# A change to a kernel

A Trainium2 kernel in raw Bass. Each change is traced through the code before it is run; then its result is given, and at the end why.

## The inputs

From the reference program:

~~~python
kernel_name = 'mk_cond_resid_d4_seqx_r4_44df15'
~~~

The reference program's inputs, by name, type and shape:

~~~text
x: float32 [8, 512, 256]
cond_1024: float32 [8, 256]
L0_cond_Wx: float32 [256, 256]
L0_cond_Wh: float32 [256, 256]
L0_cond_b: float32 [256]
L1_cond_Wx: float32 [256, 1024]
L1_cond_Wh: float32 [256, 1024]
L1_cond_b: float32 [1024]
L2_cond_w_q: float32 [256, 256]
L2_cond_b_q: float32 [256]
L2_cond_w_k: float32 [256, 256]
L2_cond_b_k: float32 [256]
L2_cond_w_v: float32 [256, 256]
L2_cond_b_v: float32 [256]
L2_cond_w_o: float32 [256, 256]
L2_cond_b_o: float32 [256]
L2_cond_w_f1: float32 [256, 1024]
L2_cond_b_f1: float32 [1024]
L2_cond_w_f2: float32 [1024, 256]
L2_cond_b_f2: float32 [256]
L2_cond_w_ada: float32 [256, 1536]
L2_cond_b_ada: float32 [1536]
L3_cond_gate_w: float32 [768, 4]
L3_cond_gate_b: float32 [4]
L3_cond_time_w: float32 [256, 8]
L3_cond_time_b: float32 [8]
L3_cond_ew1: float32 [4, 256, 1024]
L3_cond_eb1: float32 [4, 1024]
L3_cond_ew2: float32 [4, 1024, 256]
L3_cond_eb2: float32 [4, 256]
L3_cond_sw1: float32 [256, 1024]
L3_cond_sb1: float32 [1024]
L3_cond_sw2: float32 [1024, 256]
L3_cond_sb2: float32 [256]
~~~

## The kernel

This version passes the check below. Parts that the changes do not touch are left out, as marked.

~~~python
import itertools
import math
from contextlib import ExitStack
import numpy as np
import concourse.bass as bass
from concourse import mybir
fp32 = mybir.dt.float32
fp16 = mybir.dt.float16
bf16 = mybir.dt.bfloat16
u32 = mybir.dt.uint32
ALU = mybir.AluOpType
ACT = mybir.ActivationFunctionType
AX = mybir.AxisListType
P = 128
NB, T, D = 8, 512, 256
KC = D // P
CH = 16
NCH = T // CH
H, HD = 16, 16
FF = 1024
FC = FF // P
E, TOPK = 4, 2
NQ = T // P
# ... lines 24 to 27 left out
TO_HEADS = beta(HD / 2, 0.5) / beta(D / 2, 0.5)
FROM_HEADS = 1.0 / TO_HEADS
# ... lines 30 to 36 stand in the diff
    def at(self, round_, n=None):
        return self.sem, round_ * self.per + (self.per if n is None else n)
# ... lines 39 to 45 left out
class Recurrence:
    LAG = 8
    SLOTS = T + LAG
    SIGNALS = ("FI", "G", "OR", "XX", "X1", "sFI", "tG", "sO", "tR", "tC", "bFI", "bG", "bOR", "fiT", "gT", "rT", "w", "c",
               "oT", "hL", "hR", "x1", "xx", "x2", "x_in_0", "x_in_1", "x_in_2", "ld_wx0", "ld_wh0", "ld_bias", "ld_r",
               "ld_h", "ld_lstm", "zeroed", "opened")
    def __init__(self, nc, ctx, mem):
        sb = lambda n, s, d=fp32: mem.enter_context(nc.sbuf_tensor(n, s, d))
        ps = lambda n, w: mem.enter_context(nc.psum_tensor(n, [P, 512], fp32))[:, 0:w]
        self.XX = [sb(f"XX_{c}", [P, KC, CH * 2 * NB]) for c in range(3)]
        self.x1, self.x2 = ([sb(f"{n}_{par}", [P, KC, CH * NB]) for par in range(2)] for n in ("x1c", "x2c"))
        self.wx, self.wh = sb("wx", [P, KC, 4, D + D // 4]), sb("wh", [P, KC, 4, D + D // 4])
        self.bias = sb("bias", [P, D + D // 4])
# ... lines 59 to 62 left out
        self.sO, self.oT = sb("sO", [P, 64]), sb("oT", [P, KC, 32])
# ... lines 64 to 67 left out
def recurrences(nc, R, F, A, W):
    sem, LAG, SLOTS, PIECES = R.sem, R.LAG, R.SLOTS, T // 4
# ... lines 70 to 86 left out
    with nc.Block() as block:
        @block.tensor
        def _(pe):
# ... lines 90 to 112 left out
            def inputs_of_group(g, bank, cols, seeded, raises=None):
# ... lines 114 to 117 left out
                pe.wait_ge(sem["x1"], q + 1)
# ... lines 119 to 162 left out
        def _(dve):
# ... lines 164 to 172 left out
            for i in range(SLOTS):
                g, s, n = i // 4, i % 4, i - LAG
                at_pair = 2 * NB * (i % 2)
                if lstm(i):
# ... lines 177 to 189 left out
                    dve.transpose(flat(R.oT), R.sO[:, :]).then_inc(sem["oT"], 1)
                    dve.wait_ge(sem["tC"], n + 1)
                    dve.wait_ge(sem["oT"], n + 1)
# ... lines 193 to 199 left out
                if s == 0 and 0 <= q < PIECES:
# ... lines 201 to 205 left out
                    dve.tensor_tensor(by_step(piece_of(R.x1, q)), halves(inputs(4 * q, 4))[:, :, :, 0, :], four_slots(4 * q, 0), ALU.add).then_inc(sem["x1"], 1)
# ... lines 207 to 211 left out
                if s == 3 and g >= FIRST:
# ... lines 213 to 217 left out
                    dve.tensor_tensor(by_step(piece_of(R.x2, q)), by_step(piece_of(R.x1, q)), four_slots(4 * g, 1), ALU.add).then_inc(sem["x2"], 1)
# ... lines 219 to 222 left out
        def _(act):
            act.dma_start(R.wh[:, :, :, R_], A["wh"][:, :, :, R_]).then_inc(sem["ld_wh0"], 16)
            act.dma_start(R.bias[:, :], A["bias"]).then_inc(sem["ld_bias"], 16)
# ... lines 226 to 228 left out
            def bias_of_pair(m):
                if m < PAIRS:
                    act.copy(R.psOR[m % 2], R.bias[:, O_R]).then_inc(sem["bOR"], 1)
            def bias_of_group(g, bank, cols, raises):
                if 0 <= g - FIRST < PIECES:
                    act.copy(bank[g % 2], R.bias[:, cols]).then_inc(sem[raises], 1)
# ... lines 235 to 241 left out
            for i in range(SLOTS):
# ... lines 243 to 263 left out
                else:
                    if lstm(i):
                        act.wait_ge(sem["oT"], n + 1)
# ... lines 267 to 300 left out
        sb = lambda n, s, d=fp32: ctx.enter_context(nc.sbuf_tensor(n, s, d))
# ... lines 302 to 314 left out
        self.I, self.I16 = sb("I", [P, P]), sb("I16", [P, P], fp16)
        self.of["I"] = self.I
        self.vt = sb("vt", [P, NQ, H, 2 * HD])
        self.ones, self.half, self.mhalf = sb("ones_", [P, P]), sb("half", [P, NQ * 4]), sb("mhalf", [P, NQ])
class AttentionInputs:
# ... lines 320 to 325 left out
        sb = lambda n, s: mem.enter_context(nc.sbuf_tensor(n, s, fp32))
# ... lines 327 to 335 left out
        self.st6, self.mv, self.S = sb("st6r", [P, 6]), sb("mvr", [P, 2]), sb("Sr", [P, 16])
# ... lines 337 to 344 left out
    def at(self, name, chunk, n=None):
        return self.sig[name].at(chunk, n)
# ... lines 347 to 459 left out
    def vector_engine(self, dve):
        C = self.vector
        n, m, d, k, nz, small, e, s1 = (self.S[:, i:i + 1] for i in (0, 1, 5, 6, 8, 9, 10, 13))
        def slot(i):
# ... lines 464 to 466 left out
            if i == 12:
                dve.wait_ge(self.mod_ps, 1)
                dve.tensor_tensor(self.mod[:, :], self.psA[0:NB, 0:2 * E], self.timeb[:, :], ALU.add).then_inc(self.mod_made, 1)
                dve.wait_ge(self.mod_made, 1)
                dve.tensor_scalar(self.mod[:, 0:E], self.mod[:, 0:E], 1.0, None, ALU.add).then_inc(self.mod_made, 1)
# ... lines 472 to 528 left out
    def gpsimd_engine(self, pool):
        W, C, S = self.W, self.gpsimd, self.S
        n, m, a, t, y, d, k, rn, nz, rstd, zz = (S[:, i:i + 1] for i in (0, 1, 2, 3, 4, 5, 6, 7, 8, 14, 15))
        half, mhalf = W.half[:, 0:1], W.mhalf[:, 0:1]
# ... lines 533 to 536 left out
        scaled = lambda out, x, c0, c1: link(pool.tensor_scalar(out, x, c0, c1, ALU.mult, ALU.add))
# ... lines 538 to 544 left out
        for c in range(NCH):
# ... lines 546 to 560 left out
            scaled(t, t, 1.0, -1.0)
# ... lines 562 to 565 left out
            scaled(y, t, 1.0 / 15.0, 1.0 / 13.0)
            for odd in (11.0, 9.0, 7.0, 5.0, 3.0, 1.0):
                scaled(y, y, t, 1.0 / odd)
# ... lines 569 to 573 left out
            scaled(t, t, 1.0, 1e-6)
            both(t, t, mhalf, ALU.pow)
# ... lines 576 to 583 left out
class Stage:
    SIGNALS = {
        "ada25_in": 16, "x_in": 16, "qkv_in": 16, "eb_in": 64, "ew1_in_0": 16, "ew1_in_1": 16, "ew2_in_0": 16, "ew2_in_1": 16, "out": 16,
        "splT_ps": 8, "scores": 32, "av": 16, "O_ps": 4, "tT_ps": KC, "wo_ps": 1,
        "zsT_ps": KC, "u_ps": FC, "ff_ps": 1, "utot_ps": 1, "x3T_ps": KC, "logits": 1, "b6_ps": 1, "eup": STEPS, "edown": STEPS,
        "log2": 1, "squares2": 1, "a_sq": 2, "w_sq": 2, "qkv_sq": NQ, "h_sqrt": 1,
        "hi": 2 * NQ, "splT_act": 3, "exps": 32, "tT_lo": 1, "tanh": 2, "xp": 2 * NQ, "zsT_lo": 1, "u": FC, "u_sq": FC, "x3T_lo": 1,
        "l_exp": 1, "hidden": STEPS, "y_act": 2 * NQ,
# ... lines 592 to 599 stand in the diff
        self.nc, self.W, self.modrow, self.gateb = nc, W.of, W.modrow, W.gateb
        self.PS = [mem.enter_context(nc.psum_tensor(f"bank{i}", [P, 2, 512], fp32)) for i in range(4)]
        self.ada25 = sb("ada25", [P, 4, D])
# ... lines 603 to 609 stand in the diff
        self.x1, self.z, self.w = sb("x1", [P, NQ, D]), sb("z", [P, NQ, D]), sb("w_", [P, NQ, D])
        self.zT = sb("zT", [P, KC, T])
        self.big = sb("big", [P, NQ * 3 * D])
        self.qkv = self.big[:, :].rearrange("p (q a h d) -> p q a h d", q=NQ, a=3, h=H)
        self.spl, self.splT = sb("spl", [P, 2, NQ, H, 4, HD], fp16), sb("splT", [P, 2, H // 2, T], fp16)
        self.vt, self.ones, self.half, self.mhalf, self.I16 = W.vt, W.ones, W.half, W.mhalf, W.I16
# ... lines 616 to 619 left out
        self.oT, self.O = halves[0].rearrange("p (g t) -> p g t", g=H // 4), halves[1].rearrange("p (q h d) -> p q h d", q=NQ, h=H)
        self.hsq = self.spl[:, :, :, :, :, :].rearrange("p a q h s d -> p (a q h s d)").bitcast(fp32)
        self.dump, self.dump_dve, self.uss = sb("dump", [P, 8, D]), sb("dump_dve", [P, D]), sb("uss", [P, T])[:, :]
        self.usq = self.splT[:, :, :, :].rearrange("p a h t -> p (a h t)").bitcast(fp32).rearrange("p (m t) -> p m t", m=FC)
        self.acc, self.S = sb("acc", [P, 8, NQ]), sb("S", [P, 25, NQ])
        self.norm2 = Norm(self.S, sb("mv2", [P, NQ, 2]), sb("st62", [P, NQ, 6]), self.acc[:, 0, :])
        self.hs = sb("hs", [P, 4, NQ, 3 * H])
        self.gin, self.gi, self.gr = sb("gin", [P, 3, KC]), sb("gi", [P, 3, KC]), sb("gr", [1, 64])
        self.gidx, self.g6, self.b6 = sb("gidx", [1, 8], u32), sb("g6", [1, 3 * TOPK]), sb("b6", [P, 3 * TOPK])
        self.wm = sb("wm", [P, TOPK, NQ])
        self.sig = {n: Signal(nc, ctx, "s_" + n, per) for n, per in self.SIGNALS.items()}
        self.chain, self.gate_chain = Chain(nc, ctx, "chain"), Chain(nc, ctx, "gate_chain")
    def bank(self, i):
        return self.PS[i // 2][:, i % 2, :]
    def sem(self, name):
        return self.sig[name].sem
    def expert(self, n):
        return (self.W["sw1"], self.W["sw2"], self.W["sb1"]) if n == 0 else (self.ew1[n - 1], self.ew2[n - 1], self.eb1[:, n - 1, :])
    def y_bank(self, q):
        return self.bank(6 + q // 2)[:, (q % 2) * D:(q % 2 + 1) * D]
def rounds():
    return [(b, b < NB, b > 0) for b in range(NB + 1)]
def tensor_round(pe, M, b, front, experts):
    e, bank, W, I = b - 1, M.bank, M.W, M.W["I"]
    at = lambda name, round_, n=None: M.sig[name].at(round_, n)
    def up(i):
        n, m = divmod(i, FC)
# ... lines 647 to 654 stand in the diff
            pe.wait_ge(*at(f"ew1_in_{n - 1}", e))
        for k in range(KC):
            last = pe.matmul(bank(4 + i % 2), M.expert(n)[0][:, k, m * P:(m + 1) * P], M.x3T[:, k, :], start=k == 0, stop=k == KC - 1)
        last.then_inc(M.sem("eup"), 1)
# ... lines 659 to 683 stand in the diff
            for k in range(KC):
                last = pe.transpose(bank(banks[k])[:, q * P:(q + 1) * P], src[:, q, k * P:(k + 1) * P], I[:, :])
                if q == NQ - 1:
                    last.then_inc(M.sem(done), 1)
# ... lines 688 to 692 left out
    def gate_logits(bk):
        pe.wait_ge(*at("gate_in", e))
        for n in range(3):
            for k in range(KC):
                last = pe.matmul(bank(bk)[0:1, 0:E], M.gi[:, n, k:k + 1], W["gate_w"][:, n * KC + k, :], start=(n, k) == (0, 0), stop=(n, k) == (2, KC - 1))
        last.then_inc(M.sem("logits"), 1)
# ... lines 699 to 714 stand in the diff
                    last = pe.transpose(v16[:, j * 512 + q * P:j * 512 + (q + 1) * P], src, M.I16[:, :])
            last.then_inc(M.sem("splT_ps"), 1)
    units = [(g, kc) for g in range(H // 4) for kc in range(NQ)]
    def scores(n):
        g, kc = units[n]
        for pr in range(2):
            if n:
                pe.wait_ge(*at("exps", b, 2 * (n - 1) + pr + 1))
            elif pr == 0:
                pe.wait_ge(*at("splT_dve", b))
                pe.wait_ge(*at("splT_act", b))
# ... lines 726 to 729 left out
    def values(n):
        g, kc = units[n]
        pe.wait_ge(*at("exps", b, 2 * n + 2))
# ... lines 733 to 739 stand in the diff
            last = pe.matmul(bank(4 + g % 2)[32 * j:32 * j + 32, :], M.vt[:, kc, 4 * g + j, :], M.pexp[:, n % 2, j, :],
                             start=kc == 0, stop=kc == NQ - 1, tile_position=(0, 32 * j))
        last.then_inc(M.sem("av"), 1)
    def back(g):
        pe.wait_ge(*at("oT", b, g + 1))
        if g == 1 and experts:
            pe.wait_ge(*at("b6", e))
        if g >= 2:
            pe.wait_ge(*at("O", b, g - 1))
# ... lines 749 to 780 stand in the diff
                back(g - 1)
# ... lines 782 to 793 stand in the diff
            for k in range(KC):
# ... lines 795 to 812 stand in the diff
        def second(m):
# ... lines 814 to 818 left out
        for m in range(FC):
# ... lines 820 to 822 left out
                last = pe.matmul(bank(m % 2), W["wf1"][:, k, m * P:(m + 1) * P], M.zT[:, k, :], start=k == 0, stop=k == KC - 1)
# ... lines 824 to 838 stand in the diff
    f3 = lambda t: t.rearrange("p a b -> p (a b)")
    C, Gc = M.chain, M.gate_chain
    up = lambda ins, name: ins.then_inc(M.sem(name), 1)
    G = lambda i, m=8: M.gr[:, 8 * i:8 * i + m]
# ... lines 843 to 847 left out
    def gate_input():
        for n, (lo, hi) in enumerate(SEGS):
            if n == 0:
                dve.wait_ge(*at("x3T_lo", e))
                dve.wait_ge(*at("x3T_hi", e))
            Gc.link(dve.tensor_reduce(M.gin[:, n, :], M.x3T[:, :, lo:hi], AX.X, ALU.add))
# ... lines 854 to 859 left out
        Gc.link(dve.tensor_scalar(M.gi[:, 0, :], M.gi[:, 0, :], 1.0 / T, None, ALU.mult))
        dve.wait_ge(Gc.sem, Gc.n)
        up(dve.tensor_scalar(M.gi[:, 1:3, :], M.gi[:, 1:3, :], 1.0 / (T - SEG), None, ALU.mult), "gate_in")
    def gate_logits(bk):
        dve.wait_ge(*at("logits", e))
        Gc.link(dve.tensor_tensor(G(0, E), bank(bk)[0:1, 0:E], M.gateb[:, :], ALU.add))
        dve.wait_ge(Gc.sem, Gc.n)
        Gc.link(dve.tensor_tensor(G(0, E), G(0, E), M.modrow[:, e, 0:E], ALU.mult))
        dve.wait_ge(Gc.sem, Gc.n)
        Gc.link(dve.tensor_tensor(G(0, E), G(0, E), M.modrow[:, e, E:2 * E], ALU.add))
        Gc.link(dve.memset(G(2), -1.0))
        dve.wait_ge(Gc.sem, Gc.n)
        up(dve.tensor_reduce(G(1, 1), G(0, E), AX.X, ALU.max, negate=True), "l_max")
    def gate_choice():
        dve.wait_ge(*at("l_exp", e))
        Gc.link(dve.tensor_reduce(G(3, 1), G(2, E), AX.X, ALU.add))
        dve.wait_ge(Gc.sem, Gc.n)
        Gc.link(dve.reciprocal(G(3, 1), G(3, 1)))
        dve.wait_ge(Gc.sem, Gc.n)
        Gc.link(dve.tensor_scalar(G(2, E), G(2, E), G(3, 1), None, ALU.mult))
        dve.wait_ge(Gc.sem, Gc.n)
        Gc.link(dve.max(G(4), G(2)))
        dve.wait_ge(Gc.sem, Gc.n)
        up(dve.max_index(M.gidx[:, :], G(4), G(2)), "idx")
        Gc.link(dve.tensor_reduce(G(5, 1), G(4, TOPK), AX.X, ALU.add))
        dve.wait_ge(Gc.sem, Gc.n)
        Gc.link(dve.tensor_scalar(G(5, 1), G(5, 1), 1e-8, None, ALU.add))
        dve.wait_ge(Gc.sem, Gc.n)
        Gc.link(dve.reciprocal(G(5, 1), G(5, 1)))
        dve.wait_ge(Gc.sem, Gc.n)
        Gc.link(dve.tensor_scalar(G(4, TOPK), G(4, TOPK), G(5, 1), None, ALU.mult))
        dve.wait_ge(*at("idx", e))
        Gc.link(dve.tensor_copy(G(6), M.gidx[:, :]))
        dve.wait_ge(Gc.sem, Gc.n)
        for n, masked in ((0, 2.0), (1, 1.0)):
            Gc.link(dve.scalar_tensor_tensor(M.g6[:, n * TOPK:(n + 1) * TOPK], G(6, TOPK), masked, G(4, TOPK), ALU.not_equal, ALU.mult))
        up(dve.tensor_copy(M.g6[:, 2 * TOPK:3 * TOPK], G(4, TOPK)), "g6")
    def token_weights(bk):
        dve.wait_ge(*at("b6_ps", e))
        up(dve.tensor_copy(M.b6[:, :], bank(bk)[:, 0:3 * TOPK]), "b6")
        dve.wait_ge(*at("b6", e))
        for n in range(3):
            for s in range(TOPK):
                seg, fac = W["segs"][:, n, :], M.b6[:, n * TOPK + s:n * TOPK + s + 1]
                if n == 0:
                    Gc.link(dve.tensor_scalar(M.wm[:, s, :], seg, fac, None, ALU.mult))
                else:
                    Gc.link(dve.scalar_tensor_tensor(M.wm[:, s, :], seg, fac, M.wm[:, s, :], ALU.mult, ALU.add))
            dve.wait_ge(Gc.sem, Gc.n)
    def move_x3():
        if e:
            dve.wait_ge(*at("out", e - 1))
        up(dve.tensor_tensor(M.x3[:, :, :], M.x1[:, :, :], W["sb2"][:, :].unsqueeze(1).to_broadcast([P, NQ, D]), ALU.add), "x3_moved")
    def expert_biases():
        dve.wait_ge(*at("eb_in", e))
        dve.wait_ge(*at("x3_moved", e))
        for q in range(NQ):
            Gc.link(dve.scalar_tensor_tensor(M.x3[:, q, :], M.eb2[0][:, :], M.wm[:, 0, q:q + 1], M.x3[:, q, :], ALU.mult, ALU.add))
# ... lines 918 to 929 stand in the diff
    def moments(N):
# ... lines 931 to 940 left out
    def log_norm(N, batch):
        dve.wait_ge(*at("pow2", batch, 1))
# ... lines 943 to 952 left out
        centred(N, M.x1, z, M.ada25[:, 2, :], (2, 3))
        dve.wait_ge(*at("log2", batch))
# ... lines 955 to 965 left out
    def normalise(N, za, shift, batch):
        dve.wait_ge(*at("pow2", batch, 2))
# ... lines 968 to 971 left out
    def norm_ratio(N, batch):
        dve.wait_ge(*at("pow2", batch, 3))
# ... lines 974 to 987 left out
    def mobius_factors(X2, nth):
        na, ca, t0, n2, th, be, XY, Y2, den, pp, rr, t1 = (S[:, i, :] for i in (8, 9, 10, 11, 12, 13, 14, 15, 16, 17, 18, 19))
        norms = S[:, 23:25, :]
        dve.wait_ge(*at("pow_m", b, nth + 1))
# ... lines 992 to 1001 left out
        dve.wait_ge(*at("tanh", b, nth + 1))
# ... lines 1003 to 1031 left out
    def head_sums(batch, q):
        dve.wait_ge(*at("qkv_sq", batch, q + 1))
        ins = dve.tensor_reduce(hs[:, 0, q, :], M.hsq[:, q * 768:(q + 1) * 768].rearrange("p (h d) -> p h d", d=HD), AX.X, ALU.add)
        up(ins, "hss") if q == NQ - 1 else C.link(ins)
    hf, h4 = hs[:, 1], lambda t: t.rearrange("p q (a h) -> p q a h", h=H)
    def head_totals(batch):
        dve.wait_ge(C.sem, C.n)
        dve.wait_ge(*at("hss", batch))
        up(dve.tensor_reduce(acc[:, 4:7, :].rearrange("p a q -> p q a"), h4(hs[:, 0]), AX.X, ALU.add), "ss_h")
    def head_factors(batch):
        ht, tn, tr = hs[:, 2], S[:, 20:23, :].rearrange("p a q -> p q a"), hs[:, 3, :, 0:3]
        dve.wait_ge(*at("pow_h", batch))
# ... lines 1044 to 1052 left out
        dve.wait_ge(*at("h_sqrt", batch))
# ... lines 1054 to 1062 left out
    def scaled(batch, q):
        dve.wait_ge(*at("head_f", batch))
        for a in (0, 1):
            up(dve.tensor_tensor(M.qkv[:, q, a], M.qkv[:, q, a], h4(hf)[:, q, a, :].unsqueeze(2).to_broadcast([P, H, HD]), ALU.mult), "qk")
    def low_parts(batch, q):
        for a in (0, 1):
            dst = M.spl[:, a, q].rearrange("p h (s t) d -> p h s t d", t=2)
            hi = [dst[:, :, 0, :, :], dst[:, :, :, 0, :]][a]
# ... lines 1071 to 1078 stand in the diff
        up(dve.tensor_copy(M.oT[:, g, :], bank(4 + g % 2)), "oT")
    def o_moved(g):
        dve.wait_ge(*at("O_ps", b, g + 1))
        up(dve.tensor_copy(M.O[:, :, 4 * g:4 * g + 4, :].rearrange("p q h d -> p q (h d)"), bank(6 + g % 2).rearrange("p (q n) -> p q n", q=NQ)), "O")
    of_group = lambda i, g: hs[:, i, :, 4 * g:4 * g + 4]
    def o_squares(g):
        oss, ond = of_group(0, g), of_group(1, g)
        sums, squares = M.O[:, :, 4 * g:4 * g + 4, 0:HD], M.dump_dve[:, :].rearrange("p (q h d) -> p q h d", q=NQ, h=4)
        dve.wait_ge(*at("O", b, g + 1))
# ... lines 1088 to 1092 left out
        C.link(dve.reciprocal(ond, M.O[:, :, 4 * g:4 * g + 4, HD]))
    def o_scaled(g):
        ond, oh, of = (of_group(i, g) for i in (1, 2, 3))
        dve.wait_ge(*at("root_o", b, g + 1))
# ... lines 1097 to 1107 left out
        up(dve.tensor_tensor(z[:, :, 64 * g:64 * g + 64].rearrange("p q (h d) -> p q h d", h=4), M.O[:, :, 4 * g:4 * g + 4, 0:HD],
# ... lines 1109 to 1116 left out
    if b == 0:
        for q in range(NQ):
            head_sums(0, q)
        head_totals(0)
        head_factors(0)
# ... lines 1122 to 1159 stand in the diff
        o_squares(1)
        o_scaled(0)
# ... lines 1162 to 1164 left out
        oT_moved(3)
# ... lines 1166 to 1172 left out
        dve.wait_ge(*at("pow_o", b))
# ... lines 1174 to 1182 left out
        N = M.norm2
        dve.wait_ge(C.sem, C.n)
        statistics(N, M.x1, range(NQ))
        moments(N)
        centred(N, M.x1, z, M.ada25[:, 2, :], (0, 1))
# ... lines 1188 to 1192 left out
            up(dve.tensor_scalar(z[:, q, :], z[:, q, :], N.s1[:, q:q + 1], None, ALU.mult), "zs")
        dve.wait_ge(*at("zsT_ps", b, 2))
# ... lines 1195 to 1216 stand in the diff
        up(dve.tensor_copy(acc[:, 7, :], bank(0)[:, 0:NQ]), "ss_f")
        dve.wait_ge(*at("pow_f", b))
# ... lines 1219 to 1222 left out
        mobius_products((2, 3), W["bf2"], M.ada25[:, 3, :], M.x1, 1)
        mobius_factors(M.norm2.X2, 1)
        mobius_sum(1)
        for q in range(NQ):
# ... lines 1227 to 1232 stand in the diff
    up = lambda ins, name: ins.then_inc(M.sem(name), 1)
    f3 = lambda t: t.rearrange("p a b -> p (a b)")
    def hidden(*chunks):
        if not experts:
            return
# ... lines 1238 to 1255 stand in the diff
            up(ins, raises)
    def heads_squared(batch, q):
        if q == 0:
            act.wait_ge(*at("qkv_in", batch))
        up(act.activation(M.hsq[:, q * 768:(q + 1) * 768], M.qkv[:, q].rearrange("p a h d -> p (a h d)"), ACT.Square), "qkv_sq")
    def head_roots(batch):
        act.wait_ge(*at("hss", batch))
        up(act.activation(f3(hs[:, 2]), f3(hs[:, 0]), ACT.Sqrt), "h_sqrt")
    def high_parts(batch, q):
        for a in (0, 1):
            dst = M.spl[:, a, q].rearrange("p h (s t) d -> p h s t d", t=2)
            hi = [dst[:, :, 0, :, :], dst[:, :, :, 0, :]][a]
            act.wait_ge(*at("qk", batch, 2 * q + a + 1))
            up(act.copy(hi, M.qkv[:, q, a].unsqueeze(2).to_broadcast([P, H, 2, HD])), "hi")
    def mobius_squares(nth, between):
        for q in range(NQ):
            act.wait_ge(*at("a", b, NQ * nth + q + 1))
            squares(z, acc[:, 1, :], 0, q, "a_sq" if q == NQ - 1 else None)
        between()
        for q in range(NQ):
            act.wait_ge(*at("w", b, NQ * nth + q + 1))
            squares(M.w, acc[:, 2, :], 4, q, "w_sq" if q == NQ - 1 else None)
    def mobius_scaled(xa, nth):
        act.wait_ge(*at("pq", b, nth + 1))
        for q in range(NQ):
            up(act.activation(z[:, q, :], xa[:, q, :], ACT.Identity, scale=S[:, 17, q:q + 1]), "xp")
    def tanh(nth):
        act.wait_ge(*at("n2", b, nth + 1))
        up(act.activation(S[:, 12, :], S[:, 11, :], ACT.Tanh), "tanh")
    def logarithm(N, batch):
        act.wait_ge(*at("ratio2", batch))
        up(act.activation(N.t1, N.t0, ACT.Ln), "log2")
    def norm_squares(N, za, batch):
# ... lines 1289 to 1296 stand in the diff
            heads_squared(0, q)
# ... lines 1298 to 1342 stand in the diff
            act.wait_ge(*at("u", b, m + 1))
            up(act.activation(M.usq[:, m, :], M.uT[:, m, :], ACT.Square), "u_sq")
            if b + 1 < NB:
# ... lines 1346 to 1373 stand in the diff
    def power(out, base, exponent, after, name):
        pool.wait_ge(*after)
        pool.tensor_tensor(out, base, exponent, ALU.pow).then_inc(M.sem(name), 1)
    def add_outputs(n):
# ... lines 1378 to 1385 stand in the diff
    def norm_powers(N, batch, which):
        if which == 1:
            power(N.n_, N.X2, root, at("ss2", batch, 1), "pow2")
        elif which == 2:
            power(N.t1, N.t0, M.mhalf[:, :], at("ss2", batch, 2), "pow2")
        else:
            power(N.n_, N.squares, root, at("squares2", batch), "pow2")
    def mobius_power(nth):
        pool.wait_ge(*at("w_sq", b, nth + 1))
        power(S[:, 23:25, :], acc[:, 1:3, :], two_roots, at("a_sq", b, nth + 1), "pow_m")
    def head_values(batch):
        power(S[:, 20:23, :].rearrange("p a q -> p q a"), acc[:, 4:7, :].rearrange("p a q -> p q a"),
              M.half[:, 0:3 * NQ].rearrange("p (q a) -> p q a", a=3), at("ss_h", batch), "pow_h")
        hf4 = M.hs[:, 1].rearrange("p q (a h) -> p q a h", h=H)
        pool.wait_ge(*at("head_f", batch))
        for q in range(NQ):
# ... lines 1402 to 1408 stand in the diff
        power(S[:, 8, :], acc[:, 7, :], root, at("ss_t", b), "pow_o")
# ... lines 1410 to 1423 stand in the diff
    rows = lambda batch, lo, hi: ada_dram[batch:batch + 1, lo * D:hi * D].rearrange("o n -> (o n)").partition_broadcast(P)
    flat = lambda t: t.rearrange("p j d -> p (j d)")
    tokens = lambda dram, batch: dram[:, batch, :].rearrange("(q p) d -> p q d", p=P)
    def load_qkv(batch):
        sp.dma_start(M.big[:, :].rearrange("p (q d) -> p q d", q=NQ), tokens(qkv_dram, batch)).then_inc(M.sem("qkv_in"), 16)
    if b == 0:
        load_qkv(0)
    if b + 1 < NB:
        sp.wait_ge(*at("lo", b))
        sp.wait_ge(*at("vt", b))
        load_qkv(b + 1)
    if front:
# ... lines 1436 to 1438 left out
        if b:
            sp.wait_ge(*at("x_out", b - 1))
        sp.dma_start(M.rows[b % 2][:, :, :], tokens(x_dram, b)).then_inc(M.sem("x_in"), 16)
    if experts:
        sp.wait_ge(*at("idx", e))
        index = [sp.value_load(M.gidx[:, s:s + 1], min_val=0, max_val=E - 1) for s in range(TOPK)]
# ... lines 1445 to 1447 left out
        for s, ei in enumerate(index):
# ... lines 1449 to 1455 stand in the diff
def program(nc, A, out):
    with ExitStack() as ctx:
        dram = lambda n, s: nc.dram_tensor(n, s, fp32, kind="Internal").ap()
        ada_dram, mod_dram = dram("ada_scratch", (NB, 6 * D)), dram("mod_scratch", (NB, 2 * E))
        x_dram, qkv_dram = dram("x_scratch", (T, NB, D + 1)), dram("qkv_scratch", (T, NB, 3 * D))
        W = Weights(nc, ctx, A)
# ... lines 1462 to 1465 left out
        with ExitStack() as mem:
            M = Stage(nc, ctx, mem, W)
            with nc.Block() as block:
                @block.tensor
                def _(pe):
                    for b, front, experts in rounds():
                        tensor_round(pe, M, b, front, experts)
                @block.vector
                def _(dve):
                    for b, front, experts in rounds():
                        vector_round(dve, M, b, front, experts)
                @block.scalar
                def _(act):
                    for b, front, experts in rounds():
                        scalar_round(act, M, b, front, experts)
                @block.gpsimd
                def _(pool):
                    for b, front, experts in rounds():
                        gpsimd_round(pool, M, b, front, experts)
# ... lines 1485 to 1526 left out
~~~

## The check

Each version is built for the chip and then run in the instruction-level simulator with its race detector on. The run must end, and the outputs must be finite and agree with the reference within bounds. A version can fail by a data race, a semaphore race, a deadlock, NaN or inf, wrong values, a read of memory that it has not written, or a refusal by the build. The simulator fills memory that was never written with NaN and refuses most reads of bytes that still belong to an earlier tile.

## Change 1, to the kernel above

~~~diff
--- before.py
+++ after.py
@@ -30,7 +30,8 @@
 SEG = T // 3
 SEGS = [(0, SEG), (SEG, 2 * SEG), (2 * SEG, T)]
 STEPS = (1 + TOPK) * FC
-AFTER_FF, IN_NEXT = FC + 12, STEPS - 2
+LEAD, HIDDEN, IN_NEXT = 3, 5, STEPS - 3
+SPLIT_ACT, SPLIT_DVE = [(0, 0), (0, 2), (1, 0)], [(0, 1), (0, 3), (1, 1), (1, 2), (1, 3)]
 class Signal:
     def __init__(self, nc, ctx, name, per=1):
         self.sem, self.per = ctx.enter_context(nc.semaphore(name)), per
@@ -592,8 +593,8 @@
         "ss2": 2, "hss": 1, "ss_h": 1, "ss_o": 4, "ss_t": 1, "ss_f": 1, "ratio2": 1, "z2": NQ,
         "head_f": 1, "qk": 2 * NQ, "lo": 2 * NQ, "splT_dve": 5, "oT": 4, "O": 4,
         "o_t": 4, "tT_hi": 1, "a": 2 * NQ, "w": 2 * NQ, "n2": 2, "pq": 2, "zs": NQ, "zsT_hi": 1, "u_ss": FC - 1, "x_out": NQ, "x3T_hi": 1,
-        "x3_moved": 1, "gate_in": 1, "l_max": 1, "idx": 1, "g6": 1, "b6": 1, "x3_bias": NQ, "y_dve": NQ,
-        "pow2": 3, "pow_h": 1, "root_o": 4, "pow_o": 1, "pow_f": 1, "pow_m": 2, "vt": NQ, "y": 3 * NQ,
+        "x3_moved": 1, "gate_in": 1, "l_max": 1, "idx": 1, "g6": 1, "b6": 1, "x3_bias": NQ, "x3_out": NQ,
+        "pow2": 3, "pow_h": 1, "root_o": 4, "pow_o": 1, "pow_f": 1, "pow_m": 2, "vt": NQ, "y": 2 * NQ,
     }
     def __init__(self, nc, ctx, mem, W):
         sb = lambda n, s, d=fp32: mem.enter_context(nc.sbuf_tensor(n, s, d))
@@ -603,7 +604,7 @@
         self.ew1, self.ew2 = [sb(f"ew1_{i}", [P, KC, FF]) for i in range(TOPK)], [sb(f"ew2_{i}", [P, FC, D]) for i in range(TOPK)]
         self.x3, self.x3T = sb("x3", [P, NQ, D]), sb("x3T", [P, KC, T])
         self.exp_scratch = sb("exp_scratch", [P, 1])
-        self.hidden, self.weighted = sb("hidden", [P, 3, T]), sb("weighted", [P, NQ, D])
+        self.hidden, self.weighted = sb("hidden", [P, HIDDEN, T]), sb("weighted", [P, NQ, D])
         self.eb2, self.eb1 = [sb(f"eb2_{i}", [P, D]) for i in range(TOPK)], sb("eb1s", [P, TOPK, FC])
         self.rows = [sb(f"x_{par}", [P, NQ, D + 1]) for par in range(2)]
         self.x, self.X2 = [t[:, :, 0:D] for t in self.rows], [t[:, :, D] for t in self.rows]
@@ -647,8 +648,8 @@
         if i == 0:
             pe.wait_ge(*at("x3T_hi", e))
             pe.wait_ge(*at("x3T_lo", e))
-        elif front and i in (FC, FC + 1):
-            pe.wait_ge(*at("oT", b, i - FC + 3))
+        if i < 2 and front:
+            pe.wait_ge(*at("oT", b, i + 3))
         if i >= 2:
             pe.wait_ge(*at("hidden", e, i - 1))
         if n and m == 0:
@@ -659,25 +660,25 @@
     def down(i, e=e):
         n, m = divmod(i, FC)
         pe.wait_ge(*at("hidden", e, i + 1))
-        if i == 0 and e:
-            pe.wait_ge(*at("y_act", e - 1))
-        elif i == FC:
-            pe.wait_ge(*at("O" if front else "y_dve", b if front else e))
-        elif i == 2 * FC:
-            pe.wait_ge(*at("y_act", e, NQ))
+        if i == 0 and front:
+            pe.wait_ge(*at("O", b))
+        elif i == 0:
+            pe.wait_ge(*at("x3_out", e - 1))
+        elif m == 0:
+            pe.wait_ge(*at("y_act", e, n * NQ))
         if n and m == 0:
             pe.wait_ge(*at(f"ew2_in_{n - 1}", e))
         for q in range(NQ):
-            last = pe.matmul(M.y_bank(q), M.hidden[:, i % 3, q * P:(q + 1) * P], M.expert(n)[1][:, m, :],
+            last = pe.matmul(M.y_bank(q), M.hidden[:, i % HIDDEN, q * P:(q + 1) * P], M.expert(n)[1][:, m, :],
                              start=m == 0 and q % 2 == 0, stop=m == FC - 1, skip_group_check=True)
         last.then_inc(M.sem("edown"), 1)
     def steps(lo, hi):
-        if not experts:
-            return
         for i in range(lo, hi):
             up(i)
-            if i - 2 >= (FC if i >= FC else 0):
-                down(i - 2)
+            if i % FC == LEAD + 1:
+                down(i - LEAD - 1)
+            if i >= LEAD and i % FC != LEAD:
+                down(i - LEAD)
     def transposes(src, banks, done, made, round_):
         for q in range(NQ):
             pe.wait_ge(*at(made, round_, q + 1))
@@ -699,16 +700,16 @@
     def gate_factors(bk):
         pe.wait_ge(*at("g6", e))
         pe.matmul(bank(bk)[:, 0:3 * TOPK], M.ones[0:1, :], M.g6[:, :], start=True, stop=True).then_inc(M.sem("b6_ps"), 1)
-    def split_transposes(a):
+    def split_transposes(a, batch):
         for hp2 in range(H // 4):
             v16 = bank(hp2).bitcast(fp16)
-            if a == 0 and b and hp2 in (0, 2):
-                pe.wait_ge(*at("a" if hp2 else "ss_f", b - 1))
+            if a == 0 and batch and hp2 in (0, 2):
+                pe.wait_ge(*at("a" if hp2 else "ss_f", batch - 1))
             for q in range(NQ):
                 if hp2 == 0:
-                    pe.wait_ge(*at("lo", b, 2 * q + a + 1))
+                    pe.wait_ge(*at("lo", batch, 2 * q + a + 1))
                 if q == 0 and a == 1:
-                    pe.wait_ge(*at(*(("splT_act", b, hp2 // 2 + 1) if hp2 in (0, 2) else ("splT_dve", b, hp2 // 2 + 1))))
+                    pe.wait_ge(*at(*(("splT_act", batch, hp2 // 2 + 1) if hp2 in (0, 2) else ("splT_dve", batch, hp2 // 2 + 1))))
                 for j in range(2):
                     hp = 2 * hp2 + j
                     src = M.spl[:, a, q, 2 * hp:2 * hp + 2].rearrange("p h s d -> p (h s d)")
@@ -733,7 +734,8 @@
         if n == 0:
             pe.wait_ge(*at("vt", b))
             if experts:
-                pe.wait_ge(*at("hidden", e, FC))
+                pe.wait_ge(*at("x3T_lo", e))
+                pe.wait_ge(*at("x3T_hi", e))
         if kc == 0 and g >= 2:
             pe.wait_ge(*at("oT", b, g - 1))
         for j in range(4):
@@ -749,32 +751,27 @@
         for q in range(NQ):
             last = pe.transpose(bank(6 + g % 2)[:, q * P:(q + 1) * P], M.oT[:, g, q * P:(q + 1) * P], I[:, :])
         last.then_inc(M.sem("O_ps"), 1)
+    if b == 0:
+        split_transposes(0, 0)
+        split_transposes(1, 0)
+    if experts:
+        if e:
+            pe.wait_ge(*at("hidden", e - 1))
+        transposes(M.x1, (4, 5), "x3T_ps", "x_out", e)
     if front:
-        split_transposes(0)
-    if e >= 1:
-        down(IN_NEXT, e - 1)
-        pe.wait_ge(*at("hidden", e - 1))
-    if experts:
-        transposes(M.x1, (4, 5), "x3T_ps", "x_out", e)
-    if e >= 1:
-        down(IN_NEXT + 1, e - 1)
-    if front:
-        steps(0, 3)
-        split_transposes(1)
-        steps(3, FC)
-        if experts:
-            down(FC - 2)
-            down(FC - 1)
         scores(0)
         for n, (g, kc) in enumerate(units):
+            if e >= 1 and n < STEPS - IN_NEXT:
+                down(IN_NEXT + n, e - 1)
             if n + 1 < len(units):
                 scores(n + 1)
             elif experts:
-                up(FC)
-            if n == 1 and experts:
-                pe.wait_ge(*at("y_dve", e))
+                up(0)
+            if n == 4 and experts:
+                if e:
+                    pe.wait_ge(*at("x3_out", e - 1))
                 gate_logits(7)
-            if n == 7 and experts:
+            if n == 9 and experts:
                 gate_factors(7)
             values(n)
             if kc == 1 and g > 0:
@@ -782,12 +779,13 @@
         output_transposes(0)
         back(H // 4 - 1)
         if experts:
-            up(FC + 1)
-            down(FC)
-            up(FC + 2)
+            up(1)
+            up(2)
+            down(0)
+            up(3)
         output_transposes(1)
         if experts:
-            down(FC + 1)
+            up(4)
         pe.wait_ge(*at("tT_lo", b))
         pe.wait_ge(*at("tT_hi", b))
         for q in range(NQ):
@@ -795,18 +793,22 @@
                 last = pe.matmul(bank(2 + q // 2)[:, (q % 2) * D:(q % 2 + 1) * D], M.zT[:, k, q * P:(q + 1) * P], W["wo"][:, k, :], start=k == 0, stop=k == KC - 1)
         last.then_inc(M.sem("wo_ps"), 1)
         if experts:
-            up(FC + 3)
-        steps(FC + 4, AFTER_FF)
+            down(1)
+            steps(LEAD + 2, FC + LEAD + 2)
+            up(FC + LEAD + 2)
         transposes(M.z, (0, 1), "zsT_ps", "zs", b)
-    elif experts:
+        if experts:
+            down(FC + 2)
+    else:
+        for i in range(IN_NEXT, STEPS):
+            down(i, e - 1)
         steps(0, 2)
         gate_logits(0)
         steps(2, 5)
         gate_factors(0)
-        steps(5, FC)
-        down(FC - 2)
-        down(FC - 1)
-        steps(FC, AFTER_FF)
+        steps(5, STEPS)
+        for i in range(IN_NEXT, STEPS):
+            down(i)
     if front:
         pe.wait_ge(*at("zsT_lo", b))
         pe.wait_ge(*at("zsT_hi", b))
@@ -824,15 +826,25 @@
             last.then_inc(M.sem("u_ps"), 1)
             if m:
                 second(m - 1)
+        if experts:
+            up(FC + LEAD + 3)
         second(FC - 1).then_inc(M.sem("ff_ps"), 1)
+        if experts:
+            down(FC + 3)
         pe.wait_ge(*at("u_ss", b))
         for q in range(NQ):
             last = pe.matmul(bank(0)[:, q:q + 1], M.uss[:, q * P:(q + 1) * P], M.ones[:, 0:1], start=q == 0, stop=True, skip_group_check=True)
         last.then_inc(M.sem("utot_ps"), 1)
-    steps(AFTER_FF, STEPS)
-    if experts and not front:
-        down(IN_NEXT)
-        down(IN_NEXT + 1)
+        if experts:
+            steps(FC + LEAD + 4, STEPS - 3)
+        if b + 1 < NB:
+            split_transposes(0, b + 1)
+        if experts:
+            steps(STEPS - 3, STEPS - 1)
+        if b + 1 < NB:
+            split_transposes(1, b + 1)
+        if experts:
+            steps(STEPS - 1, STEPS)
 def vector_round(dve, M, b, front, experts):
     e, bank, S, acc, hs, W, z = b - 1, M.bank, M.S, M.acc, M.hs, M.W, M.z
     at = lambda name, round_, n=None: M.sig[name].at(round_, n)
@@ -918,12 +930,11 @@
         dve.wait_ge(Gc.sem, Gc.n)
         for q in range(NQ):
             up(dve.scalar_tensor_tensor(M.x3[:, q, :], M.eb2[1][:, :], M.wm[:, 1, q:q + 1], M.x3[:, q, :], ALU.mult, ALU.add), "x3_bias")
-    def shared_outputs():
-        dve.wait_ge(*at("edown", e, FC))
-        if e:
-            dve.wait_ge(*at("y", e - 1))
-        for q in range(NQ):
-            up(dve.tensor_copy(M.weighted[:, q, :], M.y_bank(q)), "y_dve")
+    def last_outputs(e):
+        dve.wait_ge(*at("y", e))
+        dve.wait_ge(*at("edown", e))
+        for q in range(NQ):
+            up(dve.scalar_tensor_tensor(M.x3[:, q, :], M.y_bank(q), M.wm[:, 1, q:q + 1], M.x3[:, q, :], ALU.mult, ALU.add), "x3_out")
     def statistics(N, xa, qs):
         for q in qs:
             C.link(dve.bn_stats(N.st6[:, q, :], xa[:, q, :]))
@@ -1071,8 +1082,8 @@
             lo = [dst[:, :, 1, :, :], dst[:, :, :, 1, :]][a]
             dve.wait_ge(*at("hi", batch, 2 * q + a + 1))
             up(dve.tensor_tensor(lo, M.qkv[:, q, a].unsqueeze(2).to_broadcast([P, H, 2, HD]), hi, ALU.subtract), "lo")
-    def splT_moved(a, hp2):
-        dve.wait_ge(*at("splT_ps", b, 4 * a + hp2 + 1))
+    def splT_moved(batch, a, hp2):
+        dve.wait_ge(*at("splT_ps", batch, 4 * a + hp2 + 1))
         up(dve.tensor_copy(M.splT[:, a, 2 * hp2:2 * hp2 + 2, :].rearrange("p j t -> p (j t)"), bank(hp2).bitcast(fp16)), "splT_dve")
     def oT_moved(g):
         dve.wait_ge(*at("av", b, NQ * (g + 1)))
@@ -1122,38 +1133,33 @@
         for q in range(NQ):
             scaled(0, q)
             low_parts(0, q)
-    if front:
-        splT_moved(0, 1)
+        for a, hp2 in SPLIT_DVE:
+            splT_moved(0, a, hp2)
     if experts:
         dve.wait_ge(*at("x3T_ps", e, 2))
         up(dve.tensor_copy(M.x3T[:, 1, :], bank(5)), "x3T_hi")
-    if front:
-        splT_moved(0, 3)
-    if experts:
         gate_input()
-    if front:
-        for hp2 in (1, 2, 3):
-            splT_moved(1, hp2)
+        if e:
+            last_outputs(e - 1)
     if experts and front:
-        shared_outputs()
         gate_logits(7)
-        move_x3()
-        gate_choice()
     elif experts:
         gate_logits(0)
         gate_choice()
         move_x3()
         token_weights(0)
         expert_biases()
-        shared_outputs()
+        last_outputs(e)
     if front:
         oT_moved(0)
         if experts:
-            token_weights(7)
-        oT_moved(1)
+            gate_choice()
         o_moved(0)
         o_squares(0)
+        oT_moved(1)
         if experts:
+            token_weights(7)
+            move_x3()
             expert_biases()
         oT_moved(2)
         o_moved(1)
@@ -1195,22 +1201,24 @@
         up(dve.tensor_copy(M.zT[:, 1, :], bank(1)), "zsT_hi")
     if front:
         heads = b + 1 < NB
+        if heads:
+            head_sums(b + 1, 0)
+            head_sums(b + 1, 1)
         for m in range(1, FC):
             dve.wait_ge(*at("u_sq", b, m + 1))
             if m > 1:
                 dve.wait_ge(*at("u_ss", b, m - 1))
             up(dve.tensor_tensor(M.uss, M.usq[:, 0, :] if m == 1 else M.uss, M.usq[:, m, :], ALU.add), "u_ss")
-            if heads and m in (1, 2):
-                head_sums(b + 1, 2 * m - 2)
-                head_sums(b + 1, 2 * m - 1)
-                if m == 2:
-                    head_totals(b + 1)
-            if heads and m == 4:
+            if heads and m == 1:
+                head_sums(b + 1, 2)
+                head_sums(b + 1, 3)
+                head_totals(b + 1)
+            if heads and m == 3:
                 head_factors(b + 1)
+            if heads and m >= 4:
+                scaled(b + 1, m - 4)
             if heads and m >= 5:
                 low_parts(b + 1, m - 5)
-            if heads and m >= 4:
-                scaled(b + 1, m - 4)
         if heads:
             low_parts(b + 1, NQ - 1)
         dve.wait_ge(*at("utot_ps", b))
@@ -1227,6 +1235,9 @@
             if q == 0:
                 dve.wait_ge(C.sem, C.n)
             up(dve.tensor_tensor(M.x1[:, q, :], M.x1[:, q, :], M.x[b % 2][:, q, :], ALU.add), "x_out")
+        if heads:
+            for a, hp2 in SPLIT_DVE:
+                splT_moved(b + 1, a, hp2)
 def scalar_round(act, M, b, front, experts):
     e, bank, S, acc, hs, W, z = b - 1, M.bank, M.S, M.acc, M.hs, M.W, M.z
     at = lambda name, round_, n=None: M.sig[name].at(round_, n)
@@ -1238,18 +1249,19 @@
         for i in chunks:
             n, m = divmod(i, FC)
             act.wait_ge(*at("eup", e, i + 1))
-            if i >= 3:
-                act.wait_ge(*at("edown", e, i - 2))
+            if i >= HIDDEN:
+                act.wait_ge(*at("edown", e, i - HIDDEN + 1))
             if i == FC:
                 act.wait_ge(*at("eb_in", e))
-            up(act.activation(M.hidden[:, i % 3, :], bank(4 + i % 2), ACT.Gelu_apprx_tanh, bias=M.expert(n)[2][:, m:m + 1]), "hidden")
-    def outputs(n, e=e):
-        if e < 0:
+            up(act.activation(M.hidden[:, i % HIDDEN, :], bank(4 + i % 2), ACT.Gelu_apprx_tanh, bias=M.expert(n)[2][:, m:m + 1]), "hidden")
+    def outputs(n):
+        if not experts:
             return
         act.wait_ge(*at("edown", e, (n + 1) * FC))
-        act.wait_ge(*at("y", e, n * NQ))
-        for q in range(NQ):
-            up(act.activation(M.weighted[:, q, :], M.y_bank(q), ACT.Identity, scale=M.wm[:, n - 1, q:q + 1]), "y_act")
+        if n or e:
+            act.wait_ge(*(at("y", e, NQ) if n else at("y", e - 1)))
+        for q in range(NQ):
+            up(act.activation(M.weighted[:, q, :], M.y_bank(q), ACT.Identity, scale=M.wm[:, 0, q:q + 1] if n else 1.0), "y_act")
     def squares(src, sums, where, q, raises=None):
         ins = act.activation(M.dump[:, where + q, :], src[:, q, :], ACT.Square, accum_out=sums[:, q:q + 1])
         if raises:
@@ -1289,8 +1301,8 @@
         for q in range(NQ):
             act.wait_ge(*at("z2", batch, q + 1))
             squares(za, N.squares, 0, q, "squares2" if q == NQ - 1 else None)
-    def splT_moved(a, hp2):
-        act.wait_ge(*at("splT_ps", b, 4 * a + hp2 + 1))
+    def splT_moved(batch, a, hp2):
+        act.wait_ge(*at("splT_ps", batch, 4 * a + hp2 + 1))
         up(act.copy(M.splT[:, a, 2 * hp2:2 * hp2 + 2, :].rearrange("p j t -> p (j t)"), bank(hp2).bitcast(fp16)), "splT_act")
     if b == 0:
         for q in range(NQ):
@@ -1298,45 +1310,40 @@
         head_roots(0)
         for q in range(NQ):
             high_parts(0, q)
+        for a, hp2 in SPLIT_ACT:
+            splT_moved(0, a, hp2)
     if front:
-        splT_moved(0, 0)
-        splT_moved(0, 2)
+        act.activation(M.exp_scratch[:, :], M.mhalf[:, 0:1], ACT.Exp)
     if experts:
         act.wait_ge(*at("x3T_ps", e, 1))
         up(act.copy(M.x3T[:, 0, :], bank(4)), "x3T_lo")
-        outputs(2, e - 1)
     if front:
-        hidden(0, 1, 2)
-        splT_moved(1, 0)
-        hidden(3, 4, 5, 6, 7)
-        act.activation(M.exp_scratch[:, :], M.mhalf[:, 0:1], ACT.Exp)
         for n in range(H // 4 * NQ):
             for pr in range(2):
                 act.wait_ge(*at("scores", b, 2 * n + pr + 1))
                 if n >= 2:
                     act.wait_ge(*at("av", b, n - 1))
                 up(act.activation(M.pexp[:, n % 2, 2 * pr:2 * pr + 2, :], M.PS[pr][:, :, :], ACT.Exp, scale=1.0 / math.sqrt(HD)), "exps")
-            if n == 3 and experts:
+            if n == 6 and experts:
                 act.wait_ge(*at("l_max", e))
                 up(act.activation(M.gr[:, 16:16 + E], M.gr[:, 0:E], ACT.Exp, bias=M.gr[:, 8:9]), "l_exp")
-        hidden(8)
+        hidden(0)
         act.wait_ge(*at("tT_ps", b, 1))
         up(act.copy(M.zT[:, 0, :], bank(0)), "tT_lo")
+        hidden(1, 2, 3, 4)
+        mobius_squares(0, lambda: None)
+        hidden(5, 6)
+        tanh(0)
+        mobius_scaled(M.x[b % 2], 0)
+        hidden(7, 8)
+        logarithm(M.norm2, b)
         hidden(9, 10)
-        mobius_squares(0, lambda: hidden(11))
-        hidden(12)
-        tanh(0)
-        hidden(13)
-        mobius_scaled(M.x[b % 2], 0)
-        hidden(14, 15)
-        logarithm(M.norm2, b)
-        hidden(16)
         norm_squares(M.norm2, z, b)
-        hidden(17)
-        outputs(1)
-        hidden(18, 19)
+        outputs(0)
+        hidden(11, 12)
         act.wait_ge(*at("zsT_ps", b, 1))
         up(act.copy(M.zT[:, 0, :], bank(0)), "zsT_lo")
+        hidden(13)
         for m in range(FC):
             act.wait_ge(*at("u_ps", b, m + 1))
             up(act.activation(M.uT[:, m, :], bank(m % 2), ACT.Identity, bias=W["bf1"][:, m:m + 1]), "u")
@@ -1346,28 +1353,38 @@
                 if m < 2:
                     heads_squared(b + 1, 2 * m)
                     heads_squared(b + 1, 2 * m + 1)
-                if m == 3:
+                if m == 2:
                     head_roots(b + 1)
                     act.activation(M.exp_scratch[:, :], M.mhalf[:, 0:1], ACT.Gelu_apprx_tanh)
                 if m >= 5:
                     high_parts(b + 1, m - 5)
         if b + 1 < NB:
             high_parts(b + 1, NQ - 1)
-        mobius_squares(1, lambda: hidden(20))
-        hidden(21)
+        hidden(14)
+        mobius_squares(1, lambda: hidden(15))
+        hidden(16)
         tanh(1)
-        hidden(22)
+        hidden(17)
         mobius_scaled(M.x1, 1)
+        hidden(18)
+        outputs(1)
+        hidden(19, 20)
+        if b + 1 < NB:
+            splT_moved(b + 1, 0, 0)
+            splT_moved(b + 1, 0, 2)
+        hidden(21, 22)
+        if b + 1 < NB:
+            splT_moved(b + 1, 1, 0)
         hidden(23)
     else:
-        if experts:
-            hidden(0, 1)
-            act.wait_ge(*at("l_max", e))
-            up(act.activation(M.gr[:, 16:16 + E], M.gr[:, 0:E], ACT.Exp, bias=M.gr[:, 8:9]), "l_exp")
-            hidden(*range(2, 18))
-            outputs(1)
-            hidden(*range(18, STEPS))
-            outputs(2)
+        hidden(0, 1)
+        act.wait_ge(*at("l_max", e))
+        up(act.activation(M.gr[:, 16:16 + E], M.gr[:, 0:E], ACT.Exp, bias=M.gr[:, 8:9]), "l_exp")
+        hidden(*range(2, 11))
+        outputs(0)
+        hidden(*range(11, 19))
+        outputs(1)
+        hidden(*range(19, STEPS))
 def gpsimd_round(pool, M, b, front, experts):
     e, S, acc = b - 1, M.S, M.acc
     at = lambda name, round_, n=None: M.sig[name].at(round_, n)
@@ -1378,8 +1395,8 @@
         if not experts:
             return
         for q in range(NQ):
-            pool.wait_ge(*(at("y_act", e, NQ * (n - 1) + q + 1) if n else at("y_dve", e, q + 1)))
-            pool.wait_ge(*(at("y", e, NQ * (n - 1) + q + 1) if n else at("x3_bias", e, q + 1)))
+            pool.wait_ge(*at("y_act", e, NQ * n + q + 1))
+            pool.wait_ge(*(at("y", e, q + 1) if n else at("x3_bias", e, q + 1)))
             pool.tensor_tensor(M.x3[:, q, :], M.x3[:, q, :], M.weighted[:, q, :], ALU.add).then_inc(M.sem("y"), 1)
     root = M.half[:, 0:NQ]
     two_roots = M.half[:, 0:2 * NQ].rearrange("p (a q) -> p a q", a=2)
@@ -1402,7 +1419,6 @@
             pool.tensor_tensor(M.vt[:, q, :, 0:HD], M.qkv[:, q, 2], hf4[:, q, 2, :].unsqueeze(2).to_broadcast([P, H, HD]), ALU.mult).then_inc(M.sem("vt"), 1)
     if b == 0:
         head_values(0)
-    add_outputs(0)
     if front:
         for g in range(H // 4):
             power(M.hs[:, 2, :, 4 * g:4 * g + 4], M.hs[:, 0, :, 4 * g:4 * g + 4], M.half[:, :].rearrange("p (q h) -> p q h", h=4), at("ss_o", b, g + 1), "root_o")
@@ -1410,14 +1426,14 @@
         mobius_power(0)
         norm_powers(M.norm2, b, 1)
         norm_powers(M.norm2, b, 2)
-    add_outputs(1)
+        norm_powers(M.norm2, b, 3)
+    add_outputs(0)
     if front:
-        norm_powers(M.norm2, b, 3)
         if b + 1 < NB:
             head_values(b + 1)
         power(S[:, 8, :], acc[:, 7, :], root, at("ss_f", b), "pow_f")
         mobius_power(1)
-    add_outputs(2)
+    add_outputs(1)
 def sync_round(sp, M, A, b, front, experts, x_dram, qkv_dram, ada_dram, out):
     e = b - 1
     at = lambda name, round_, n=None: M.sig[name].at(round_, n)
@@ -1449,7 +1465,7 @@
             sp.dma_start(M.ew1[s][:, :, :], A["ew1"][bass.ds(ei, 1)].rearrange("o p k n -> p (o k) n")).then_inc(M.sem(f"ew1_in_{s}"), 16)
             sp.dma_start(M.ew2[s][:, :, :], A["ew2"][bass.ds(ei, 1)].rearrange("o p k n -> p (o k) n")).then_inc(M.sem(f"ew2_in_{s}"), 16)
     if experts:
-        sp.wait_ge(*at("y", e))
+        sp.wait_ge(*at("x3_out", e))
         sp.dma_start(out[e].rearrange("(q p) d -> p q d", p=P), M.x3[:, :, :]).then_inc(M.sem("out"), 16)
     if b == NB:
         sp.wait_ge(*at("out", e))
~~~

### Trace

1. The hunks in order:
 - Constants: `LEAD, HIDDEN, IN_NEXT = 3, 5, 21`, and the lists `SPLIT_ACT` (3) and `SPLIT_DVE` (5).
 - Signals: `y_dve` goes, `x3_out` (4) arrives, `y` becomes 8.
 - `hidden` grows from 3 to 5 slots of T.
 - Tensor: new waits in `up`/`down`, new `steps`, `split_transposes(a, batch)` moved to the end of the previous round, and banks 0-3, 4-5 and 6-7 rescheduled.
 - Vector: `shared_outputs` becomes `last_outputs`, gate work is re-ordered, head work moves earlier, `splT_moved` takes a batch.
 - Scalar: `hidden`, `outputs` and exps re-ordered.
 - Pool: two `add_outputs`, not three.
 - Sync: the store waits on `x3_out`.

2. Does `steps` issue every `down` once? `if i % FC == LEAD + 1` gives `down(i - 4)`; `if i >= LEAD and i % FC != LEAD` gives `down(i - 3)`. So i=3 gives none, i=4 gives 0 and 1, i=10 gives 7, i=11 none, i=12 gives 8 and 9, i=20 gives 16 and 17, i=23 gives 20. Left over are 21, 22, 23, which is `range(IN_NEXT, STEPS)`. A front round issues up 0, 1, 2, down 0, up 3, 4, down 1, `steps(5, 13)`, up 13, down 10, up 14, down 11, `steps(15, 21)`, `(21, 23)`, `(23, 24)`. Every index appears once, so `eup` and `edown` reach 24.

3. Can a hidden slot be overwritten early? `hidden(i)` waits `edown` i-4 for i>=5, so slot 0 at i=5 waits for down 0. For i<5 the previous readers are downs 20..23 of e-1, with no explicit wait. `hidden(0)` waits `eup` of round e, and up 0 follows `down(23, e-1)` (loop n=2) on TensorE, whose matmuls the Trainium skill says complete in program order. Closed.

4. Does the front round jam between TensorE and ScalarE? `up(12)` needs hidden 0..10, and `down(8)` needs `y_act` 4. ScalarE runs `hidden(9, 10)`, `norm_squares`, `outputs(0)`; that last waits `edown` 8, which is down 7 at i=10. `z2` comes from VectorE work needing only wo and pool powers, and `norm_powers(..., 3)` now precedes `add_outputs(0)`. `up(13)` needs hidden 0..11; `hidden(11)` needs eup 12 and edown 7. `hidden(12)` needs eup 13, already issued. `zsT_ps` then follows up 13. `hidden(13)` needs eup 14 and edown 9, both earlier. No cycle here.

5. The second half: `up(17)` needs hidden 15, inside `mobius_squares(1)`, after `a` of VectorE, which needs `ff_ps` and `pow_f`. Pool reaches `pow_f` after `add_outputs(0)` (y_act 4 done) and `head_values(b + 1)`. `outputs(1)` waits edown 16 (i=18) and `y` 4. `down(16)` at i=20 waits `y_act` 8, which precedes `hidden(19, 20)`; up 20 needs only hidden 0..18. Up 21 needs hidden 0..19 and up 22 needs 0..20, both before ScalarE's first split copies or fed by eup 20 and 21. Up 23 needs 0..21; `hidden(21, 22)` needs eup 22, 23 and edown 17, 18. It advances.

6. Head work for b+1: ScalarE squares at m=0 and 1. VectorE calls `head_sums` 0, 1 before its loop, then 2, 3 and totals at m=1; `head_roots` at ScalarE m=2 needs `hss` only. `head_factors` at m=3 follows `u_sq` 4, after the roots. `high_parts(b + 1, m - 5)` at m=5 needs `scaled` 0 from VectorE m=4, and `low_parts` 0 at m=5 needs those. The last pair, 3, uses `scaled` at m=7. Closed.

7. `usq` is `splT` bitcast: does a split copy for b+1 overwrite squares still being summed? `split_transposes(0, b + 1)` waits `ss_f` of b at hp2=0, and `ss_f` follows all `u_ss`; every copy waits `splT_ps`. Banks 2, 3 wait all 8 of `a`. `split_transposes(1)` waits `splT_act` 1, `splT_dve` 1, `splT_act` 2, `splT_dve` 2, matching the lists' order. `hsq` aliases `spl`; squares of b+2 come after the transposes of b+1, through `u_ps`. Ordered.

8. Banks 6-7 at the round boundary: downs 21..23 of e-1 run at n=0..2, then `last_outputs(e - 1)` waits `y` 8 and `edown` 24. `gate_logits(7)` at n=4 waits `x3_out`. `back(0)` at n=5 waits `oT` 1, which VectorE raises after `last_outputs`. `gate_factors(7)` at n=9 waits `g6`, and `back(1)` later in the same iteration waits `b6`. `gate_choice` needs `l_exp`, raised after ScalarE's n=6; that needs scores 14 and av 5, both issued before n=9. `down(0)` waits `O` 4 before claiming these banks. Closed.

9. Banks 4-5: x1 transposes wait `hidden` of e-1; `values(0)` waits `x3T_lo` and `x3T_hi`. `up(0)` waits `oT` 3 and `up(1)` `oT` 4. VectorE reaches `oT_moved(2)` only after `move_x3` (out e-1) and `eb_in`. SP stores e-1 in its round b-1, after `x3_out` e-1, which precedes this on VectorE. SP blocked there has already issued `load_qkv(b)`, so nothing required for n=0..2 is missing. No circular wait.

10. x3 accumulation: bias, then pool adds shared (4) and first expert (8), then `last_outputs` with `M.wm[:, 1]`. `token_weights` of the next round comes later on VectorE and after `y`, so ScalarE's `wm[:, 0]` read is finished. The sum is shared plus two weighted experts, once each. `M.y_bank(q)` is the only PSUM input, as the Trainium skill requires.

11. New expert weights could overwrite operands of downs 21..23. SP waits `idx` of e, which follows `logits` at n=4, after `down(23, e-1)`. That closes it, whatever lines 1445-1447 add.

12. Last round: downs 21..23 of e-1, up 0, 1, gate on bank 0 (safe through `x_out`), `down(0)` waits `x3_out` of e-1. `outputs(0)` after hidden 10 (edown 8 at i=10) feeds down 8 at i=12; `outputs(1)` after hidden 18 feeds down 16 at i=20. `last_outputs(e)` releases the store. Round 0 splits at its top and skips every expert call.

13. Space: `hidden` adds 4 KiB per partition; the total cannot be formed, since lines 616-619 and the weights are left out.

14. No fault emerges. The riskiest new access is the split copy into `splT` over `usq`, closed by the `"ss_f"` wait at hp2=0. The forecast is a pass, with residual doubt on space and hidden aliases.

Verdict before the run: it passes the check (chance of passing: 80 in 100).

### Result

The version passed the check. It also gave the right result on a Trainium2 chip.

## Why change 1 passed

A near version failed with a data race:

~~~text
RaceCondition: Single-core race (core 0)
WRITE(hidden) without proper synchronization with prior op READ(hidden) which is PE instruction #17550, but this WRITE is only synchronized with PE instructions through #17541.
Prior Instruction I-39594 :  PE Matmult wait:S[s_hidden]>=2 out=[dt.float32@bank3_set:[[1024, 128], [1, 256]]] in=[dt.float32@W_sw2_set+256:[[2048, 128], [1, 256]], dt.float32@hidden_set+512:[[2560, 128], [1, 128]]] start_tensor_calc=False stop_tensor_calc=False tile_size=(128, 128) tile_position=(0, 0) 
[cut]
~~~

From that version to this one:

~~~diff
--- before.py
+++ after.py
@@ -1254,5 +1254,5 @@
             if i == FC:
                 act.wait_ge(*at("eb_in", e))
-            up(act.activation(M.hidden[:, i % 3, :], bank(4 + i % 2), ACT.Gelu_apprx_tanh, bias=M.expert(n)[2][:, m:m + 1]), "hidden")
+            up(act.activation(M.hidden[:, i % HIDDEN, :], bank(4 + i % 2), ACT.Gelu_apprx_tanh, bias=M.expert(n)[2][:, m:m + 1]), "hidden")
     def outputs(n):
         if not experts:
~~~

The easiest break is the `hidden` ring, whose depth is used in three places beside its allocation: `down` reads `M.hidden[:, i % HIDDEN, ...]`, the activation writes `M.hidden[:, i % HIDDEN, :]`, and the guard is `if i >= HIDDEN` with `edown` at `i - HIDDEN + 1`. With `HIDDEN` = 5, step 5 reuses slot 0 and waits for `edown` 1, that is `down(0)`. Steps 0 to 4 of a front round rest on `eup`, since `up(0)` follows the previous expert's last `down` on TensorE.

The near version wrote `i % 3` and kept the other two. The message's prior read is `down(1)`: it waits `S[s_hidden]>=2` and reads `hidden_set+512`, slot 1 of a 2560-element row. The message does not name the write; likely it is `hidden(4)`, since 4 % 3 = 1. That write has no `edown` wait, because 4 < 5, only `eup` 5, and TensorE issues `up(4)` before `down(1)`.

`hidden(3)` on slot 0 would be ordered, as `up(3)` follows `down(0)`. In the passing version step 4 writes slot 4, so `down(1)` is undisturbed.

The deciding rule, that a writer must wait for its slot's last reader, comes from code and message; completion of matmuls in program order is in the Trainium skill.

The trace in hindsight. Step 3 decided it: the guard with HIDDEN = 5 and the order of `up(0)` after the last `down` close slot reuse.

Step 3, "the previous readers are downs 20..23 of e-1": these use slots 0 to 3; slot 4 was last read by down 19. That is also before `up(0)`, so the conclusion stands.

Step 4, "needing only wo and pool powers": the printed VectorE code also waits for `tanh` and `log2` from ScalarE. Both are issued there before `norm_squares`, so no cycle arises.

Step 11 sets lines 1445-1447 aside, and step 13 could not form the space total; the build and both runs settle space and the hidden-alias doubt of step 14 for this version.

To carry over. When a ring buffer's depth changes, check that the writer's index, the reader's index and the guard's threshold and offset use the same depth. For the first writes, which carry no guard, find the instruction order that protects each slot.
